# A change to a kernel

A Trainium2 kernel in raw Bass. Each change is traced through the code before it is run; then its result is given, and at the end why.

## The inputs

From the reference program:

~~~python
kernel_name = 'mk_seq_preln_d2_jaxref_r4_27be50'
~~~

The reference program's inputs, by name, type and shape:

~~~text
L0_attn_x: float32 [2, 2048, 256]
L0_attn_Wq: float32 [256, 256]
L0_attn_Wk: float32 [256, 256]
L0_attn_Wv: float32 [256, 256]
L0_attn_Wo: float32 [256, 256]
L0_attn_gw: float32 [1, 16]
L0_attn_sw: float32 [1, 16]
L0_ffn_w1: float32 [256, 1024]
L0_ffn_b1: float32 [1024]
L0_ffn_w2: float32 [1024, 256]
L0_ffn_b2: float32 [256]
L1_attn_Wq: float32 [256, 128]
L1_attn_Wk: float32 [256, 128]
L1_attn_Wv: float32 [256, 256]
L1_attn_gk_w1: float32 [256, 16]
L1_attn_gk_w2: float32 [16, 128]
L1_attn_gk_b2: float32 [128]
L1_attn_Wg: float32 [256, 256]
L1_attn_g_norm_w: float32 [64]
L1_attn_Wo: float32 [256, 256]
L1_ffn_router_weight: float32 [8, 256]
L1_ffn_correction_bias: float32 [8]
L1_ffn_w_gate: float32 [8, 256, 128]
L1_ffn_w_up: float32 [8, 256, 128]
L1_ffn_w_down: float32 [8, 128, 256]
L1_ffn_sw_gate: float32 [256, 128]
L1_ffn_sw_up: float32 [256, 128]
L1_ffn_sw_down: float32 [128, 256]
~~~

## The kernel

This version passes the check below. Parts that the changes do not touch are left out, as marked.

~~~python
import concourse.bass as bass
from concourse import mybir
from contextlib import ExitStack
P = 128
B, L, D = 2, 2048, 256
UT = 512
NT = UT // P
NU = B * L // UT
KT = D // P
F1 = 1024
NF = F1 // P
H0, D0 = 16, 16
HH = P // D0
H1, DK, DV = 4, 32, 64
NE, IE = 8, 128
EPS = 1e-5
GCLIP = 1e-6
LOG_GCLIP = -13.815510557964274
GATE_NORM = 16.0
SPREAD = 43.0
def layout(parts):
    at, out = 0, {}
    for name, cols in parts:
        out[name] = at
        at += cols
    return out, at
W1, W1_COLS = layout([("k", KT * D), ("gate", P), ("v", KT * D), ("q", KT * D), ("o", KT * D),
                      ("w1", KT * F1), ("w2", NF * D)])
W2, W2_COLS = layout([("router", KT * NE)]
                     + [(f"{n}{e}", KT * IE) for e in range(NE + 1) for n in ("wg", "wu", "wd")])
WG, WG_COLS = layout([("q", KT * 128), ("k", KT * 128), ("vg", KT * 512), ("w1", KT * 16), ("o", KT * D)])
SM, SM_COLS = layout([("swbd", P), ("gkw2", P), ("ident", P), ("causal", P), ("bd16", P), ("bd32", D),
                      ("hm16", HH), ("hm32", H1), ("tri", NE * NE), ("sel", NE), ("b1", NF), ("gkb", 1),
                      ("gnw", DV), ("b2", D), ("cbias", NE)])
PIECE = 1024
def pieces(cols):
    return [(a, min(PIECE, cols - a)) for a in range(0, cols, PIECE)]
def _l0_uses():
    out = ["K0", "Z0", "K1", "Z1", "R0", "V0", "R1", "V1"]
    for hf in range(2):
        out += [f"Q{hf}", f"KT{hf}", f"dS{hf}"] + [f"A{hf}{c}{g}" for c in range(NT) for g in range(2)]
    return out + ["xT0", "xT1", "W0", "W1"]
USES = {
# ... lines 44 to 49 left out
RING = {"l0": 2, "l1": 2, "ffn": 3, "moe": 3}
for _s, _u in USES.items():
    assert len(_u) % RING[_s] == 0
def build(nc, x, wm1, wm2, wg, small, scratch, out):
    f32, f32r = mybir.dt.float32, mybir.dt.float32r
    ALU = mybir.AluOpType
    ACT = mybir.ActivationFunctionType
    AX = mybir.AxisListType
    ctx = ExitStack()
    with ctx:
        def sb(name, shape, dt=f32):
            return ctx.enter_context(nc.sbuf_tensor(name, shape, dt))
        sems = {}
        def S(name):
            if name not in sems:
                sems[name] = ctx.enter_context(nc.semaphore(name))
            return sems[name]
        START_AT_ONE = ["free_A0", "free_A1", "free_B0", "free_B1", "free_B2", "accB_free", "ffn_hl", "ffn_dn",
                        "sto0", "sto1"]
        def at(name, n):
            return n + 1 if name in START_AT_ONE else n
        def wait(eng, name, n):
            if not (isinstance(n, int) and n <= 0):
                eng.wait_ge(S(name), at(name, n))
        MCOLS = max(W1_COLS, W2_COLS)
# ... lines 75 to 81 left out
        zeros = sb("zeros", [P, 1])
# ... lines 83 to 90 left out
        qp = sb("qp", [P, UT])
        qx = sb("qx", [P, 2, 4, P])
        VX = 4 * (P + D0)
        vx = sb("vx", [P, 2, VX + 64])
        vtok = sb("vtok", [P, NT, D])
# ... lines 96 to 119 left out
        psA = [ctx.enter_context(nc.psum_tensor(f"psA{i}", [P, UT], f32)) for i in range(2)]
        accA = ctx.enter_context(nc.psum_tensor("accA", [P, UT], f32))
        psB = [ctx.enter_context(nc.psum_tensor(f"psB{i}", [P, UT], f32)) for i in range(3)]
        accB = [ctx.enter_context(nc.psum_tensor(f"accB{i}", [P, UT], f32)) for i in range(2)]
        def col(name, n, rows=P):
            return sm[0:rows, SM[name]:SM[name] + n]
# ... lines 126 to 143 left out
            def claim(self, eng):
                wait(eng, self.free, self.n)
            def filled(self, eng):
                eng.wait_ge(S(self.full), self.n + 1)
            def emptied(self, eng):
                eng.wait_ge(S(self.free), at(self.free, self.n + 1))
        STREAM = {"l0": "a", "l1": "a", "ffn": "b", "moe": "b"}
        LAST_XT = {"l0": "Q1", "ffn": f"h{NF - 1}", "l1": "k", "moe": "u8"}
        def seq(kind, u):
            return (NU if kind in ("l1", "moe") else 0) + u
        def xt_unused(eng, kind, u):
            if kind == "ffn":
                wait(eng, "ffn_dn", u * NF)
            elif isinstance(u, int) and u == 0:
                if kind in ("l1", "moe"):
                    k = "l0" if kind == "l1" else "ffn"
                    Use(k, NU - 1, LAST_XT[k]).filled(eng)
            else:
                Use(kind, u - 1, LAST_XT[kind]).filled(eng)
        def bc(ap, axis, shape):
            return ap.unsqueeze(axis).to_broadcast(shape)
        def flat(ap):
            return ap.rearrange("p a b -> p (a b)")
        def mm3(pe, psum, wh, wl, xh, xl, first, last):
            pe.matmul(psum, wh, xh, start=first, stop=False, skip_group_check=True)
            pe.matmul(psum, wh, xl, start=False, stop=False, skip_group_check=True)
            return pe.matmul(psum, wl, xh, start=False, stop=last, skip_group_check=True)
        def proj(pe, psum, t, wh, wl, at, stride, m):
            for k in range(KT):
                c = at + k * stride
                last = mm3(pe, psum, wh[:, c:c + m], wl[:, c:c + m], ln[t]["h"][:, k, :], ln[t]["l"][:, k, :],
                           k == 0, k == KT - 1)
            return last
        def ln_dve(dve, kind, u, xsrc):
# ... lines 178 to 183 left out
            dve.tensor_tensor(df[:, :], st[:, :, 1], st[:, :, 4], ALU.subtract).then_inc(S(f"df_{t}"), 1)
            dve.tensor_tensor(mv[:, :, 0], st[:, :, 1], st[:, :, 4], ALU.add).then_inc(S(f"sm_{t}"), 1)
            dve.tensor_tensor(mv[:, :, 1], st[:, :, 2], st[:, :, 5], ALU.add).then_inc(S(f"m2_{t}"), 1)
            dve.wait_ge(S(f"df_{t}"), n * 2 + 1)
            dve.tensor_tensor(df[:, :], df[:, :], df[:, :], ALU.mult).then_inc(S(f"df_{t}"), 1)
            dve.wait_ge(S(f"sm_{t}"), n * 2 + 1)
            dve.tensor_scalar(mv[:, :, 0], mv[:, :, 0], 0.5, None, ALU.mult).then_inc(S(f"sm_{t}"), 1)
            dve.wait_ge(S(f"m2_{t}"), n + 1)
            dve.wait_ge(S(f"df_{t}"), n * 2 + 2)
            dve.scalar_tensor_tensor(out=mv[:, :, 1], in0=df[:, :], scalar=D / 4.0, in1=mv[:, :, 1], op0=ALU.mult,
                                     op1=ALU.add).then_inc(S(f"mv_{t}"), 1)
        def norm_dve(dve, kind, u, xsrc):
            t, n = STREAM[kind], seq(kind, u)
# ... lines 197 to 199 left out
            for j in range(NT):
# ... lines 201 to 205 left out
                dve.tensor_scalar(d["xn"][:, j % 2, :], xsrc[:, j, :], d["mv"][:, j, 0:1], d["rs"][:, j:j + 1],
                                  ALU.subtract, ALU.mult).then_inc(S(f"xn_{t}"), 1)
        def ln_act(act, kind, u):
            t, n = STREAM[kind], seq(kind, u)
            d = ln[t]
            act.wait_ge(S(f"mv_{t}"), n + 1)
            act.activation(d["rs"][:, :], d["mv"][:, :, 1], ACT.Ln, bias=cst[:, 0:1], scale=1.0 / D).then_inc(S(f"lv_{t}"), 1)
            act.wait_ge(S(f"lv_{t}"), n + 1)
            act.activation(d["rs"][:, :], d["rs"][:, :], ACT.Exp, scale=-0.5).then_inc(S(f"rs_{t}"), 1)
        def xt_names(kind):
            if kind == "ffn":
                return [(f"xT{h}{f}", f, 2 * h, 2) for h in range(2) for f in range(KT)]
            return [(f"xT{f}", f, 0, NT) for f in range(KT)]
# ... lines 219 to 235 left out
        def xt_act(act, kind, u):
            t = STREAM[kind]
            xt_unused(act, kind, u)
            for name, f, j0, nj in xt_names(kind):
                use = Use(kind, u, name)
                use.filled(act)
                act.activation(ln[t]["h"][:, f, j0 * P:(j0 + nj) * P], use.ps[:, 0:nj * P], ACT.Copy)\
                   .then_inc(S(f"xh_{kind}"), 1)
        def xt_dve(dve, kind, u):
            t = STREAM[kind]
            names = xt_names(kind)
            for i, (name, f, j0, nj) in enumerate(names):
                use = Use(kind, u, name)
                dve.wait_ge(S(f"xh_{kind}"), u * len(names) + i + 1)
                dve.tensor_tensor(ln[t]["l"][:, f, j0 * P:(j0 + nj) * P], use.ps[:, 0:nj * P],
                                  ln[t]["h"][:, f, j0 * P:(j0 + nj) * P], ALU.subtract).then_inc(S(use.free), 1)
        def xt_ready(pe, kind, u):
            for name, *_ in xt_names(kind):
                Use(kind, u, name).emptied(pe)
        def wo_pe(pe, kind, u, wh, wl, at):
            for i in range(2):
                use = Use(kind, u, f"W{i}")
                use.claim(pe)
                for jj in range(2):
                    j = 2 * i + jj
                    for k in range(KT):
                        last = mm3(pe, use.ps[:, jj * D:(jj + 1) * D], oh[:, k, j * P:(j + 1) * P],
                                   ol[:, k, j * P:(j + 1) * P], wh[:, at + k * D:at + (k + 1) * D],
                                   wl[:, at + k * D:at + (k + 1) * D], jj == 0 and k == 0, jj == 1 and k == KT - 1)
                last.then_inc(S(use.full), 1)
        def wo_dve(dve, kind, U):
            u, p, q = U
            wait(dve, f"sto{p}", 16 * (q + (NU // 2 if kind == "l1" else 0)))
            for i in range(2):
                use = Use(kind, u, f"W{i}")
                use.filled(dve)
                dve.tensor_tensor(flat(x1[:, p, 2 * i:2 * i + 2, :]), flat(x0[:, p, 2 * i:2 * i + 2, :]),
                                  use.ps[:, :], ALU.add).then_inc(S(use.free), 1)
        def x1_ready(eng, kind, u):
            for i in range(2):
                Use(kind, u, f"W{i}").emptied(eng)
        def n0(u, hf, c, g):
            return u * 16 + hf * 8 + c * 2 + g
        def l0_pe(pe, U, s):
            u, p, q = U
            if s == 1:
                xt_pe(pe, "l0", u)
            elif s in (2, 3):
                hf = s - 2
                if s == 2:
                    xt_ready(pe, "l0", u)
                    if isinstance(u, int) and u == 0:
                        pe.wait_ge(S("w_lo"), L0_PIECES)
                use = Use("l0", u, f"K{hf}")
                use.claim(pe)
                proj(pe, use.ps[:, :], "a", mh, ml, W1["k"] + hf * P, D, P).then_inc(S(use.full), 1)
                use = Use("l0", u, f"Z{hf}")
                use.claim(pe)
                c = W1["gate"]
                mm3(pe, use.ps[:, :], mh[:, c:c + P], ml[:, c:c + P], ln["a"]["h"][:, hf, :],
                    ln["a"]["l"][:, hf, :], True, True).then_inc(S(use.full), 1)
            elif s in (4, 5):
                hf = s - 4
                use = Use("l0", u, f"R{hf}")
                use.claim(pe)
                Use("l0", u, f"K{hf}").emptied(pe)
                pe.matmul(use.ps[:, :], col("swbd", P), kf[:, hf, :], start=True, stop=True)\
                  .then_inc(S(use.full), 1)
                use = Use("l0", u, f"V{hf}")
                use.claim(pe)
                for i in range(2):
                    j = 2 * hf + i
                    for k in range(KT):
                        c = W1["v"] + k * D
                        last = mm3(pe, use.ps[:, i * D:(i + 1) * D], ln["a"]["h"][:, k, j * P:(j + 1) * P],
                                   ln["a"]["l"][:, k, j * P:(j + 1) * P], mh[:, c:c + D], ml[:, c:c + D],
                                   i == 0 and k == 0, i == 1 and k == KT - 1)
                last.then_inc(S(use.full), 1)
            elif s in (6, 12):
                hf = (s - 6) // 6
                use = Use("l0", u, f"Q{hf}")
                use.claim(pe)
                proj(pe, use.ps[:, :], "a", mh, ml, W1["q"] + hf * P, D, P).then_inc(S(use.full), 1)
                if hf == 1:
                    l0_out(pe, U, 0, NT - 1)
            elif s in (7, 13):
                hf = (s - 7) // 6
                use = Use("l0", u, f"KT{hf}")
                use.claim(pe)
                pe.wait_ge(S("l0_kw"), u * 2 + hf + 1)
                for c in range(NT):
                    last = pe.transpose(use.ps[:, c * P:(c + 1) * P], kf[:, hf, c * P:(c + 1) * P], ident)
                last.then_inc(S(use.full), 1)
            elif s in (8, 14):
                hf = (s - 8) // 6
                use = Use("l0", u, f"dS{hf}")
                use.claim(pe)
                Use("l0", u, f"KT{hf}").emptied(pe)
# ... lines 334 to 347 left out
        def l0_scores(pe, U, hf, c):
            u = U[0]
            for g in range(2):
                use = Use("l0", u, f"A{hf}{c}{g}")
                use.claim(pe)
                pe.wait_ge(S("l0_qx"), n0(u, hf, c, g) + 1)
                pe.matmul(use.ps[:, :], kf[:, hf, c * P:(c + 1) * P], flat(qx[:, g, :, :]), start=True,
                          stop=True).then_inc(S(use.full), 1)
        def l0_out(pe, U, hf, c):
            u, p, q = U
            o = accA[:, c * P:(c + 1) * P]
            if c == 0:
                wait(pe, "l0_ol", u * 2 + hf)
                state = st0[:, p, hf, :]
            else:
                pe.wait_ge(S("l0_sx"), u * 6 + hf * 3 + c)
                state = sx[:, c - 1, :]
            pe.matmul(o, state, qp[:, c * P:(c + 1) * P], start=c == 0, stop=False,
                      skip_group_check=True).then_inc(S("l0_inter"), 1)
            for g in range(2):
                m = n0(u, hf, c, g)
                pe.wait_ge(S("l0_vx"), m + 1)
                Use("l0", u, f"A{hf}{c}{g}").emptied(pe)
                for h in range(4):
                    last = pe.matmul(o, vx[:, g, h * P:(h + 1) * P], am[:, (2 * c + g) % 4, h * P:(h + 1) * P],
                                     start=False, stop=c == NT - 1 and g == 1 and h == 3, skip_group_check=True)
                last.then_inc(S("l0_av"), 1)
        def l0_act(act, U, s):
            u, p, q = U
# ... lines 377 to 412 left out
            elif s in (13, 18):
                hf = 0 if s == 13 else 1
                act.wait_ge(S("l0_av"), n0(u, hf, NT - 1, 1) + 1)
                if not (isinstance(u, int) and u == 0):
                    Use("l0", u - 1, "W1").filled(act)
                act.activation(oh[:, hf, :], accA[:, :], ACT.Copy).then_inc(S("l0_oh"), 1)
        def l0_dve(dve, U, s):
# ... lines 420 to 426 left out
            elif s in (2, 3):
                hf = s - 2
                use = Use("l0", u, f"Z{hf}")
                use.filled(dve)
                dve.tensor_scalar(t1[:, hf, :], use.ps[:, :], LOG_GCLIP, None, ALU.max).then_inc(S(use.free), 1)
            elif s in (4, 5):
                hf = s - 4
                m = u * 2 + hf + 1
                dve.wait_ge(S("l0_nlg"), m)
                dve.tensor_tensor_scan(t1[:, hf, :], t1[:, hf, :], zeros[:, 0:1].to_broadcast([P, UT]),
                                       cum[:, p, hf:hf + 1], ALU.add, ALU.add).then_inc(S("l0_cum"), 1)
                use = Use("l0", u, f"R{hf}")
                use.filled(dve)
                dve.wait_ge(S("l0_er"), m)
                dve.tensor_tensor(kf[:, hf, :], kf[:, hf, :], use.ps[:, :], ALU.mult).then_inc(S(use.free), 1)
                dve.wait_ge(S("l0_cum"), m)
                dve.tensor_copy(cum[:, p, hf:hf + 1], t1[:, hf, UT - 1:UT]).then_inc(S("l0_car"), 1)
# ... lines 444 to 446 left out
            elif s in (6, 12):
                hf = (s - 6) // 6
                m = u * 2 + hf + 1
                if hf == 0:
                    for h in range(2):
                        dve.wait_ge(S("l0_lg"), m + h)
                        dve.tensor_tensor(t3[:, h, :], t3[:, h, :], t1[:, h, :], ALU.add).then_inc(S("l0_sum"), 1)
                    for h in range(2):
                        dve.wait_ge(S("l0_ew"), m + h)
                        dve.tensor_tensor(kf[:, h, :], kf[:, h, :], t3[:, h, :], ALU.mult).then_inc(S("l0_kw"), 1)
                use = Use("l0", u, f"Q{hf}")
                use.filled(dve)
                wait(dve, "l0_inter", u * 8 + hf * 4)
                dve.wait_ge(S("l0_gc"), m)
                dve.scalar_tensor_tensor(out=qp[:, :], in0=gg[:, hf, :], scalar=GCLIP, in1=use.ps[:, :],
                                         op0=ALU.add, op1=ALU.mult).then_inc(S(use.free), 1)
            elif s in (7, 13):
                hf = (s - 7) // 6
# ... lines 465 to 469 left out
            elif s in (8, 14):
# ... lines 471 to 473 left out
                use.filled(dve)
                wait(dve, "l0_inter", u * 8 + hf * 4)
                dve.tensor_tensor(dst[:, :].rearrange("p (c e) -> p c e", c=NT),
                                  use.ps[:, :].rearrange("p (c e) -> p c e", c=NT),
                                  bc(col("bd16", P), 1, [P, NT, P]), ALU.mult).then_inc(S(use.free), 1)
                use.emptied(dve)
                dve.tensor_tensor(sx[:, 0, :], st0[:, p, hf, :], dst[:, 0:P], ALU.add).then_inc(S("l0_sx"), 1)
                for c in range(1, NT - 1):
                    dve.wait_ge(S("l0_sx"), m + c)
# ... lines 483 to 496 left out
                wo_dve(dve, "l0", U)
        def l0_mask(dve, U, hf, c):
            u = U[0]
            for g in range(2):
                use = Use("l0", u, f"A{hf}{c}{g}")
                use.filled(dve)
                wait(dve, "l0_av", n0(u, hf, c, g) - 3)
                dve.tensor_tensor(am[:, (2 * c + g) % 4, :].rearrange("p (h t) -> p h t", h=4),
                                  use.ps[:, :].rearrange("p (h t) -> p h t", h=4),
                                  bc(causal, 1, [P, 4, P]), ALU.mult).then_inc(S(use.free), 1)
        def l0_low(dve, U, hf):
            dve.wait_ge(S("l0_oh"), U[0] * 2 + hf + 1)
            dve.tensor_tensor(ol[:, hf, :], accA[:, :], oh[:, hf, :], ALU.subtract).then_inc(S("l0_ol"), 1)
        def l0_pool(pool, U, s):
            u, p, q = U
            if s not in (7, 8, 9, 10, 13, 14, 15, 16):
                return
            hf, c = (s - 7) // 6, (s - 7) % 6
            for g in range(2):
                m = n0(u, hf, c, g)
                Use("l0", u, f"Q{hf}").emptied(pool)
                if c == 0:
                    if not (isinstance(u, int) and u == 0 and hf == 0):
                        Use("l0", u - 1 if hf == 0 else u, f"A{1 - hf}{NT - 1}{g}").filled(pool)
                else:
                    Use("l0", u, f"A{hf}{c - 1}{g}").filled(pool)
                h0 = 4 * g
                pool.tensor_tensor(qx[:, g, :, :], bc(qp[:, c * P:(c + 1) * P], 1, [P, 4, P]),
                                   bc(col("hm16", HH)[:, h0:h0 + 4], 2, [P, 4, P]), ALU.mult)\
                    .then_inc(S("l0_qx"), 1)
            for g in range(2):
                m = n0(u, hf, c, g)
                Use("l0", u, f"V{c // 2}").emptied(pool)
                wait(pool, "l0_av", m - 1)
                d = vx[:, g, g * 64:g * 64 + VX].rearrange("p (h x) -> p h x", x=P + D0)[:, :, 0:D0]
                at = hf * P + g * 64
                v = vtok[:, c, at:at + 64].rearrange("p (h e) -> p h e", e=D0)
                pool.tensor_tensor(d, v, bc(zeros[:, 0:1], 2, [P, 4, D0]), ALU.add).then_inc(S("l0_vx"), 1)
        def ffn_pe(pe, U, s):
            u, p, q = U
            if s == 1:
                xt_pe(pe, "ffn", u)
            elif s >= 2:
                j = s - 2
                if j == 0:
                    xt_ready(pe, "ffn", u)
                    if isinstance(u, int) and u == 0:
                        pe.wait_ge(S("w_lo"), M1_PIECES)
                if j < NF:
                    use = Use("ffn", u, f"h{j}")
                    use.claim(pe)
                    proj(pe, use.ps[:, :], "b", mh, ml, W1["w1"] + j * P, F1, P).then_inc(S(use.full), 1)
                if j >= 2:
                    i = j - 2
                    pe.wait_ge(S("ffn_hl"), at("ffn_hl", u * NF + i + 1))
                    down_pe(pe, "ffn", u, i, NF, W1["w2"] + i * D, "ffn_dn")
        def down_pe(pe, kind, u, i, n, at, done):
            if i == 0:
                wait(pe, "accB_free", seq(kind, u) * 2)
            for j in range(NT):
                last = mm3(pe, accB[j // 2][:, (j % 2) * D:(j % 2 + 1) * D], hh[:, i % 2, j * P:(j + 1) * P],
                           hl[:, i % 2, j * P:(j + 1) * P], mh[:, at:at + D], ml[:, at:at + D],
                           i == 0 and j % 2 == 0, i == n - 1 and j % 2 == 1)
            last.then_inc(S(done), 1)
        def ffn_act(act, U, s):
# ... lines 562 to 566 left out
            elif s - 2 < NF:
                j = s - 2
                use = Use("ffn", u, f"h{j}")
                use.filled(act)
                wait(act, "ffn_hl", u * NF + max(j - 1, 0))
                act.activation(hfull[:, j % 2, :], use.ps[:, :], ACT.Gelu, bias=col("b1", NF)[:, j:j + 1])\
                   .then_inc(S(use.free), 1)
        def ffn_dve(dve, U, s):
# ... lines 575 to 581 left out
            elif s - 2 < NF:
                j = s - 2
                Use("ffn", u, f"h{j}").emptied(dve)
                wait(dve, "ffn_dn", u * NF + max(j - 1, 0))
                dve.tensor_copy(hh[:, j % 2, :], hfull[:, j % 2, :]).then_inc(S("ffn_hh"), 1)
                dve.wait_ge(S("ffn_hh"), u * NF + j + 1)
                dve.tensor_tensor(hl[:, j % 2, :], hfull[:, j % 2, :], hh[:, j % 2, :], ALU.subtract)\
                   .then_inc(S("ffn_hl"), 1)
            elif s == 11:
                dve.wait_ge(S("ffn_xb"), u + 1)
                dve.wait_ge(S("ffn_dn"), at("ffn_dn", u * NF + NF))
                resid_dve(dve, U)
        def resid_dve(dve, U):
            p = U[1]
            for i in range(2):
                x = flat(x1[:, p, 2 * i:2 * i + 2, :])
                dve.tensor_tensor(x, x, accB[i][:, :], ALU.add).then_inc(S("accB_free"), 1)
        def ffn_pool(pool, U, s):
            u, p, q = U
            if s == 1:
                pool.wait_ge(S("xn_b"), seq("ffn", u) * NT + NT)
                pool.tensor_tensor(x1[:, p, :, :], x1[:, p, :, :], bc(col("b2", D), 1, [P, NT, D]), ALU.add)\
                    .then_inc(S("ffn_xb"), 1)
        def l1_pe(pe, U, s):
# ... lines 606 to 608 left out
            elif s == 2:
                xt_ready(pe, "l1", u)
                if isinstance(u, int) and u == 0:
                    pe.wait_ge(S("w_lo"), M1_PIECES + G_PIECES)
                use = Use("l1", u, "low")
                use.claim(pe)
                proj(pe, use.ps[0:16, :], "a", gh, gl, WG["w1"], 16, 16).then_inc(S(use.full), 1)
                l1_vg(pe, U, 0)
            elif s == 3:
# ... lines 618 to 630 left out
            elif s == 7:
                wait(pe, "l1_acc", u * 3)
                Use("l1", u, "k").emptied(pe)
                for c in range(NT):
# ... lines 635 to 669 left out
        def l1_vg(pe, U, c):
            use = Use("l1", U[0], f"vg{c}")
            use.claim(pe)
            for k in range(KT):
                w = WG["vg"] + k * 512
                last = mm3(pe, use.ps[:, :], ln["a"]["h"][:, k, c * P:(c + 1) * P],
                           ln["a"]["l"][:, k, c * P:(c + 1) * P], gh[:, w:w + 512], gl[:, w:w + 512],
                           k == 0, k == KT - 1)
            last.then_inc(S(use.full), 1)
# ... lines 679 to 692 left out
        def l1_act(act, U, s):
# ... lines 694 to 703 left out
            elif s == 3:
                use = Use("l1", u, "zg")
                use.filled(act)
                act.activation(t1[:, 0, :], use.ps[:, :], ACT.Abs, bias=col("gkb", 1)).then_inc(S("l1_ab"), 1)
                act.activation(t2[:, 0, :], use.ps[:, :], ACT.Relu, bias=ngkb[:, 0:1], scale=-1.0)\
                   .then_inc(S(use.free), 1)
                act.wait_ge(S("l1_ab"), u + 1)
                act.activation(t1[:, 0, :], t1[:, 0, :], ACT.Exp, scale=-1.0).then_inc(S("l1_ea"), 1)
                act.wait_ge(S("l1_ea"), u + 1)
                act.activation(t1[:, 0, :], t1[:, 0, :], ACT.Ln, bias=1.0).then_inc(S("l1_la"), 1)
                l1_gate_act(act, U, 1)
            elif s == 4:
                act.wait_ge(S("l1_dm"), u + 1)
                act.activation(dec[:, :], dmid[:, :], ACT.Exp, scale=1.0 / GATE_NORM).then_inc(S("l1_dec"), 1)
                act.wait_ge(S("l1_ex"), u + 1)
                act.activation(t1[:, 0, :], t2[:, 0, :], ACT.Exp, scale=-1.0 / GATE_NORM).then_inc(S("l1_eq"), 1)
                act.activation(t3[:, 0, :], t2[:, 0, :], ACT.Exp, scale=1.0 / GATE_NORM).then_inc(S("l1_ek"), 1)
                l1_gate_act(act, U, 2)
            elif s == 5:
                l1_gate_act(act, U, 3)
            elif s in (10, 12):
                i = (s - 10) // 2
                m = u * 2 + i + 1
                act.wait_ge(S("l1_o"), u * NT + 2 * i + 2)
                act.activation(kf[:, 1, :], accA[:, :], ACT.Square).then_inc(S("l1_sq"), 1)
                act.wait_ge(S("l1_ss"), m)
                act.activation(rr[:, i, :], ss[:, i, :], ACT.Ln, scale=1.0 / DV, bias=cst[:, 0:1])\
                   .then_inc(S("l1_ls"), 1)
                act.wait_ge(S("l1_ls"), m)
                act.activation(rr[:, i, :], rr[:, i, :], ACT.Exp, scale=-0.5).then_inc(S("l1_rr"), 1)
            elif s == 13:
                if isinstance(u, int) and u == 0:
                    Use("l0", NU - 1, "W1").filled(act)
                else:
                    Use("l1", u - 1, "W1").filled(act)
                for f in range(KT):
                    use = Use("l1", u, f"oT{f}")
                    use.filled(act)
                    act.activation(oh[:, f, :], use.ps[:, :], ACT.Copy).then_inc(S("l1_oh"), 1)
        def l1_gate_act(act, U, c):
            u = U[0]
            m = u * NT + c + 1
            use = Use("l1", u, f"vg{c}")
            use.filled(act)
            act.activation(vtok[:, c, :], use.ps[:, 0:D], ACT.Copy).then_inc(S("l1_v"), 1)
            act.activation(gate1[:, c, :], use.ps[:, D:2 * D], ACT.Exp, scale=-1.0).then_inc(S("l1_g1"), 1)
            act.wait_ge(S("l1_g1"), m)
            act.activation(gate1[:, c, :], gate1[:, c, :], ACT.Ln, bias=1.0).then_inc(S("l1_g2"), 1)
            act.wait_ge(S("l1_g2"), m)
            act.activation(gate1[:, c, :], gate1[:, c, :], ACT.Exp, scale=-1.0).then_inc(S("l1_g3"), 1)
        def l1_gate_dve(dve, U, c):
            u = U[0]
            use = Use("l1", u, f"vg{c}")
            dve.wait_ge(S("l1_g3"), u * NT + c + 1)
            dve.tensor_tensor(gate1[:, c, :], gate1[:, c, :], use.ps[:, D:2 * D], ALU.mult)\
               .then_inc(S(use.free), 1)
        def l1_dve(dve, U, s):
            u, p, q = U
            if s == 0:
                dve.wait_ge(S(f"ld{p}"), 16 * (q + 1 + NU // 2))
                ln_dve(dve, "l1", u, x0[:, p])
            elif s == 1:
# ... lines 766 to 769 left out
            elif s == 3:
                dve.wait_ge(S("l1_la"), u + 1)
                Use("l1", u, "zg").emptied(dve)
                dve.tensor_tensor(t1[:, 0, :], t1[:, 0, :], t2[:, 0, :], ALU.add).then_inc(S("l1_nl"), 1)
                dve.wait_ge(S("l1_nl"), u + 1)
                dve.tensor_tensor_scan(t1[:, 0, :], t1[:, 0, :], zeros[:, 0:1].to_broadcast([P, UT]), 0.0,
                                       ALU.add, ALU.add).then_inc(S("l1_cum"), 1)
                dve.wait_ge(S("l1_cum"), u + 1)
                dve.tensor_copy(mid[:, p, 1:NT + 1], t1[:, 0, :].rearrange("p (c t) -> p c t", c=NT)[:, :, P // 2 - 1])\
# ... lines 779 to 782 left out
                dve.tensor_tensor(t2[:, 0, :].rearrange("p (c t) -> p c t", c=NT),
                                  t1[:, 0, :].rearrange("p (c t) -> p c t", c=NT),
                                  bc(mid[:, p, 1:NT + 1], 2, [P, NT, P]), ALU.subtract).then_inc(S("l1_rel"), 1)
                dve.wait_ge(S("l1_dm"), u + 1)
                dve.tensor_tensor(mid[:, p, 0:1], mid[:, p, NT:NT + 1], t1[:, 0, UT - 1:UT], ALU.subtract)\
# ... lines 788 to 794 left out
            elif s == 6:
# ... lines 796 to 798 left out
                dve.scalar_tensor_tensor(out=qp[:, :], in0=use.ps[:, :], scalar=DK ** -0.5, in1=t1[:, 0, :],
                                         op0=ALU.mult, op1=ALU.mult).then_inc(S(use.free), 1)
                use = Use("l1", u, "k")
                use.filled(dve)
                dve.wait_ge(S("l1_ek"), u + 1)
                dve.tensor_tensor(kf[:, 0, :], use.ps[:, :], t3[:, 0, :], ALU.mult).then_inc(S(use.free), 1)
            elif s == 7:
                dve.wait_ge(S("l1_kt"), u + 1)
                dve.tensor_copy(flat(ktok[:, :, :]), accA[:, :]).then_inc(S("l1_acc"), 1)
                dve.wait_ge(S("l1_dec"), u + 1)
                wait(dve, "l1_st", u * 8)
                l1_decay(dve, U, 0)
            elif 8 <= s <= 12:
                c = s - 8
                if c in (1, 2):
                    use = Use("l1", u, f"dS{c - 1}")
                    use.filled(dve)
                    wait(dve, "l1_st", u * 8 + 1 if c == 1 else u * 8 + 5)
                    dve.tensor_tensor(dst[:, :].rearrange("p (c e) -> p c e", c=2),
                                      use.ps[:, :].rearrange("p (c e) -> p c e", c=2),
                                      bc(col("bd32", D), 1, [P, 2, D]), ALU.mult).then_inc(S(use.free), 1)
                    use.emptied(dve)
                    for i in range(2):
# ... lines 822 to 853 left out
        def l1_decay(dve, U, c):
            dve.tensor_scalar(sd[:, c, :], st1[:, U[1], :], dec[:, c:c + 1], None, ALU.mult)\
               .then_inc(S("l1_st"), 1)
# ... lines 857 to 879 left out
        def l1_gated(pool, U, i):
            u = U[0]
            pool.wait_ge(S("l1_acc"), u * 3 + 2 + i)
            pool.wait_ge(S("l1_gw"), u * NT + 2 * i + 2)
            pool.tensor_tensor(t3[:, i, :], t3[:, i, :], gg[:, i, :], ALU.mult).then_inc(S("l1_on"), 1)
# ... lines 885 to 956 left out
        ROUTE = 16
        def route_dve(dve, u):
            k = [0]
            def link(ins):
                k[0] += 1
                ins.then_inc(S("moe_rt"), 1)
                dve.wait_ge(S("moe_rt"), u * ROUTE + k[0])
# ... lines 964 to 987 left out
            assert k[0] == ROUTE
            dve.tensor_reduce(dn[:, 0, :], cw[:, :, :], axis=AX.X, op=ALU.add).then_inc(S("moe_ds"), 1)
            dve.wait_ge(S("moe_ds"), u * 2 + 1)
            dve.tensor_scalar(dn[:, 1, :], dn[:, 0, :], 1e-20, None, ALU.add).then_inc(S("moe_ds"), 1)
            dve.wait_ge(S("moe_ds"), u * 2 + 2)
            dve.reciprocal(dn[:, 0, :], dn[:, 1, :]).then_inc(S("moe_rd"), 1)
# ... lines 994 to 1001 left out
        def moe_dve(dve, U, s):
# ... lines 1003 to 1016 left out
            elif 4 <= s <= 12:
                e = s - 4
                n = u * (NE + 1) + e
                h = hfull[:, e % 2, :]
                wait(dve, "moe_hl", n - min(e, 1))
                if isinstance(u, int) and u == 0 and e < 2:
                    dve.wait_ge(S("ffn_hl"), at("ffn_hl", NU * NF))
                use = Use("moe", u, f"g{e}")
                dve.wait_ge(S("moe_sg"), n + 1)
                dve.tensor_tensor(h, sg[:, e % 2, :], use.ps[:, :], ALU.mult).then_inc(S(use.free), 1)
                use.emptied(dve)
                use = Use("moe", u, f"u{e}")
                use.filled(dve)
                if e < NE:
                    dve.tensor_tensor(sg[:, e % 2, :], h, use.ps[:, :], ALU.mult).then_inc(S(use.free), 1)
                    use.emptied(dve)
                    use = Use("moe", u, f"c{e}")
                    use.filled(dve)
                    dve.tensor_tensor(h, sg[:, e % 2, :], use.ps[:, :], ALU.mult).then_inc(S(use.free), 1)
                else:
                    dve.tensor_tensor(h, h, use.ps[:, :], ALU.mult).then_inc(S(use.free), 1)
            elif s == 15:
                dve.wait_ge(S("moe_dn"), u * (NE + 1) + NE + 1)
                resid_dve(dve, U)
        def moe_h_ready(eng, u, e):
            Use("moe", u, f"c{e}" if e < NE else f"u{e}").emptied(eng)
        def moe_pool(pool, U, s):
            u, p, q = U
            if 5 <= s <= 13:
                e = s - 5
                n = u * (NE + 1) + e
                pool.wait_ge(S("moe_hh"), n + 1)
                pool.tensor_tensor(hl[:, e % 2, :], hfull[:, e % 2, :], hh[:, e % 2, :], ALU.subtract)\
                    .then_inc(S("moe_hl"), 1)
        N_STEPS = {"l0": 20, "ffn": 12, "l1": 15, "moe": 16}
        ORDER = {
            "l0": "a2 b0 a3 b1 a4 a5 a6 b2 b3 b4 a7 a8 b5 a9 b6 a10 a11 b7 a12 a13 b8 a14 b9 a15 a16 b10 c0 a17 a18 "
                  "c1 b11 a19",
            "l1": "a2 b0 b1 a3 b2 a4 a5 b3 a6 b4 a7 b5 a8 b6 a9 b7 a10 b8 a11 b9 a12 c0 b10 a13 c1 b11 a14 "
                  "b12 b13 b14 b15",
        }
        def beside(a, ua, b, ub, uc):
            units = {"a": (a, ua), "b": (b, ub), "c": (a, uc)}
            return [(*units[x_[0]], int(x_[1:])) for x_ in ORDER[a].split() if units[x_[0]][1] is not None]
        def unit(u):
            return (u, u % 2, u // 2)
        def program(eng, fns, prep, edge):
            def run(steps):
                for kind, U, s in steps:
                    fns[kind](eng, U, s)
            def phase(a, b, after):
                edge(a, "start", None)
                for n, (kind, U, s) in enumerate([(a, unit(0), 0), (a, unit(0), 1)]
                                                 + beside(a, unit(0), b, None, unit(1))):
                    for i in after.get(n, ()):
                        prep(i)
                    fns[kind](eng, U, s)
                with eng.Fori(0, (NU - 2) // 2) as i:
                    for r in range(2):
                        edge(a, "round", (2 * i + r, r, i))
                        run(beside(a, (2 * i + r + 1, 1 - r, i + r), b, (2 * i + r, r, i), (2 * i + r + 2, r, i + 1)))
                        edge(b, "stored", (2 * i + r, r, i))
                run(beside(a, unit(NU - 1), b, unit(NU - 2), None))
                edge(b, "stored", unit(NU - 2))
                edge(b, "tables", None)
                run([(b, unit(NU - 1), s) for s in range(N_STEPS[b])])
                edge(b, "stored", unit(NU - 1))
            phase("l0", "ffn", {2: range(L0_PIECES)}
                  | {8 + i: [L0_PIECES + i] for i in range(M1_PIECES - L0_PIECES + G_PIECES)})
            phase("l1", "moe", {2 + i: [M2_AT + i] for i in range(M2_PIECES)})
        PIECES = [(wm1, mh, ml, a, n) for a, n in pieces(W1_COLS)] + [(wg, gh, gl, a, n) for a, n in pieces(WG_COLS)] \
            + [(wm2, mh, ml, a, n) for a, n in pieces(W2_COLS)]
        M1_PIECES, G_PIECES, M2_PIECES = (len(pieces(c)) for c in (W1_COLS, WG_COLS, W2_COLS))
        M2_AT = M1_PIECES + G_PIECES
        L0_PIECES = -(-W1["w1"] // PIECE)
        N_INIT = 8
        def nothing(*_):
            pass
        block = ctx.enter_context(nc.Block())
        @block.sync
        def _(sp):
            def load(src, U, wait_on=None):
                u, p, q = U
                sp.dma_start(x0[:, p, :, :], src[bass.ds(u, 1)].rearrange("a p j d -> p (a j) d"))\
                  .then_inc(S(f"ld{p}"), 16)
            def piece(i):
                if i >= 2:
                    sp.wait_ge(S("w_lo"), i - 1)
                src, _, _, a, n = PIECES[i]
                sp.dma_start(stage[:, i % 2, 0:n], src[:, a:a + n]).then_inc(S(f"w_ld{i % 2}"), 16)
            def edge(kind, what, U):
                if what == "start" and kind == "l1":
                    for p in range(2):
                        sp.wait_ge(S(f"sto{p}"), at(f"sto{p}", 16 * (NU // 2)))
                        load(scratch, unit(p))
                elif what == "round":
                    u, p, q = U
                    x1_ready(sp, kind, u)
                    load(x if kind == "l0" else scratch, (u + 2, p, q))
                elif what == "stored":
                    u, p, q = U
                    sp.wait_ge(S("accB_free"), at("accB_free", seq(kind, u) * 2 + 2))
                    dst_ = scratch if kind == "ffn" else out
                    sp.dma_start(dst_[bass.ds(u, 1)].rearrange("a p j d -> p (a j) d"), x1[:, p, :, :])\
                      .then_inc(S(f"sto{p}"), 16)
            sp.dma_start(sm[:, :], small).then_inc(S("ld_sm"), 16)
            load(x, unit(0))
            load(x, unit(1))
            steps = {k: nothing for k in N_STEPS}
            program(sp, steps, piece, edge)
            for p in range(2):
                sp.wait_ge(S(f"sto{p}"), at(f"sto{p}", 16 * NU))
        @block.gpsimd
        def _(pool):
            for t in (st0, cum, st1, mid, zeros, vx):
                pool.memset(t[tuple(slice(None) for _ in t.shape)], 0.0).then_inc(S("init"), 1)
            pool.memset(cst[:, 0:1], EPS).then_inc(S("init"), 1)
            pool.memset(cst[:, 1:2], GCLIP).then_inc(S("init"), 1)
            for i, name in enumerate(START_AT_ONE):
                pool.memset(cst[:, i + 2:i + 3], 0.0).then_inc(S(name), 1)
            pool.wait_ge(S("init"), N_INIT)
            pool.wait_ge(S("ld_sm"), 16)
            program(pool, {"l0": l0_pool, "ffn": ffn_pool, "l1": l1_pool, "moe": moe_pool}, nothing, nothing)
        @block.scalar
        def _(act):
            act.wait_ge(S("ld_sm"), 16)
            act.wait_ge(S("init"), N_INIT)
            act.activation(ngkb[:, :], col("gkb", 1), ACT.Copy, scale=-1.0).then_inc(S("ngkb"), 1)
            act.wait_ge(S("ngkb"), 1)
            def split_high(i):
                act.wait_ge(S(f"w_ld{i % 2}"), 16 * (i // 2 + 1))
                if i == M2_AT:
                    act.wait_ge(S("ffn_dn"), at("ffn_dn", NU * NF))
                    Use("l0", NU - 1, "W1").filled(act)
                _, hi, lo, a, n = PIECES[i]
                act.activation(hi[:, a:a + n], stage[:, i % 2, 0:n], ACT.Copy).then_inc(S("w_hi"), 1)
            def edge(kind, what, U):
                if what == "start" or what == "tables" and kind == "ffn":
                    act.preload_act_table_set("natural_log_exp_and_others")
            program(act, {"l0": l0_act, "ffn": ffn_act, "l1": l1_act, "moe": moe_act}, split_high, edge)
        @block.vector
        def _(dve):
            dve.wait_ge(S("init"), N_INIT)
            dve.wait_ge(S("ld_sm"), 16)
            dve.tensor_copy(selr[:, :], col("sel", NE, 16)).then_inc(S("selr"), 1)
            def split_low(i):
                _, hi, lo, a, n = PIECES[i]
                dve.wait_ge(S("w_hi"), i + 1)
                dve.tensor_tensor(lo[:, a:a + n], stage[:, i % 2, 0:n], hi[:, a:a + n], ALU.subtract)\
                   .then_inc(S("w_lo"), 1)
            program(dve, {"l0": l0_dve, "ffn": ffn_dve, "l1": l1_dve, "moe": moe_dve}, split_low, nothing)
        @block.tensor
        def _(pe):
            pe.wait_ge(S("ld_sm"), 16)
            pe.wait_ge(S("selr"), 1)
            program(pe, {"l0": l0_pe, "ffn": ffn_pe, "l1": l1_pe, "moe": moe_pe}, nothing, nothing)
def kernel(**inputs):
# ... lines 1174 to 1178 left out
    def ktiles(w):
        k, n = w.shape
        return w.reshape(k // P, P, n).transpose(1, 0, 2).reshape(P, -1)
    def pack(cols, at, parts):
        out = np.zeros((P, cols), f32)
        for name, w in parts.items():
            out[0:w.shape[0], at[name]:at[name] + w.shape[1]] = w
        return out
    def block_diag(row):
        out = np.zeros((HH, D0, HH, D0), f32)
        for h in range(HH):
            out[h, :, h, :] = row.reshape(D0, 1)
        return out.reshape(P, P)
# ... lines 1192 to 1194 left out
        "w1": ktiles(a["L0_ffn_w1"]), "w2": ktiles(a["L0_ffn_w2"])})
# ... lines 1196 to 1203 left out
                            "w1": ktiles(a["L1_attn_gk_w1"]), "o": ktiles(a["L1_attn_Wo"])})
# ... lines 1205 to 1224 left out
    args = [nc.dram_tensor(f"in_{k}", v.shape, dt, kind="ExternalInput").ap() for k, v in arrays.items()]
    scratch = nc.dram_tensor("between", (NU, P, NT, D), dt, kind="Internal").ap()
    out = nc.dram_tensor("out", (NU, P, NT, D), dt, kind="ExternalOutput").ap()
# ... lines 1228 to 1232 left out
~~~

## The check

Each version is built for the chip and then run in the instruction-level simulator with its race detector on. The run must end, and the outputs must be finite and agree with the reference within bounds. A version can fail by a data race, a semaphore race, a deadlock, NaN or inf, wrong values, a read of memory that it has not written, or a refusal by the build. The simulator fills memory that was never written with NaN and refuses most reads of bytes that still belong to an earlier tile.

## Change 1, to the kernel above

~~~diff
--- before.py
+++ after.py
@@ -285,7 +285,7 @@
                 if s == 2:
                     xt_ready(pe, "l0", u)
                     if isinstance(u, int) and u == 0:
-                        pe.wait_ge(S("w_lo"), L0_PIECES)
+                        pe.wait_ge(S("w_lo"), pieces_to(W1["v"]))
                 use = Use("l0", u, f"K{hf}")
                 use.claim(pe)
                 proj(pe, use.ps[:, :], "a", mh, ml, W1["k"] + hf * P, D, P).then_inc(S(use.full), 1)
@@ -303,6 +303,8 @@
                   .then_inc(S(use.full), 1)
                 use = Use("l0", u, f"V{hf}")
                 use.claim(pe)
+                if isinstance(u, int) and u == 0:
+                    pe.wait_ge(S("w_lo"), pieces_to(W1["q"]))
                 for i in range(2):
                     j = 2 * hf + i
                     for k in range(KT):
@@ -315,6 +317,8 @@
                 hf = (s - 6) // 6
                 use = Use("l0", u, f"Q{hf}")
                 use.claim(pe)
+                if isinstance(u, int) and u == 0:
+                    pe.wait_ge(S("w_lo"), pieces_to(W1["w1"]))
                 proj(pe, use.ps[:, :], "a", mh, ml, W1["q"] + hf * P, D, P).then_inc(S(use.full), 1)
                 if hf == 1:
                     l0_out(pe, U, 0, NT - 1)
@@ -509,29 +513,27 @@
             dve.tensor_tensor(ol[:, hf, :], accA[:, :], oh[:, hf, :], ALU.subtract).then_inc(S("l0_ol"), 1)
         def l0_pool(pool, U, s):
             u, p, q = U
-            if s not in (7, 8, 9, 10, 13, 14, 15, 16):
+            if s < 7 or s == 12 or s > 17:
                 return
             hf, c = (s - 7) // 6, (s - 7) % 6
-            for g in range(2):
-                m = n0(u, hf, c, g)
-                Use("l0", u, f"Q{hf}").emptied(pool)
-                if c == 0:
-                    if not (isinstance(u, int) and u == 0 and hf == 0):
+            if c < NT:
+                for g in range(2):
+                    Use("l0", u, f"Q{hf}").emptied(pool)
+                    if c > 0:
+                        Use("l0", u, f"A{hf}{c - 1}{g}").filled(pool)
+                    elif not (isinstance(u, int) and u == 0 and hf == 0):
                         Use("l0", u - 1 if hf == 0 else u, f"A{1 - hf}{NT - 1}{g}").filled(pool)
-                else:
-                    Use("l0", u, f"A{hf}{c - 1}{g}").filled(pool)
-                h0 = 4 * g
-                pool.tensor_tensor(qx[:, g, :, :], bc(qp[:, c * P:(c + 1) * P], 1, [P, 4, P]),
-                                   bc(col("hm16", HH)[:, h0:h0 + 4], 2, [P, 4, P]), ALU.mult)\
-                    .then_inc(S("l0_qx"), 1)
-            for g in range(2):
-                m = n0(u, hf, c, g)
-                Use("l0", u, f"V{c // 2}").emptied(pool)
-                wait(pool, "l0_av", m - 1)
-                d = vx[:, g, g * 64:g * 64 + VX].rearrange("p (h x) -> p h x", x=P + D0)[:, :, 0:D0]
-                at = hf * P + g * 64
-                v = vtok[:, c, at:at + 64].rearrange("p (h e) -> p h e", e=D0)
-                pool.tensor_tensor(d, v, bc(zeros[:, 0:1], 2, [P, 4, D0]), ALU.add).then_inc(S("l0_vx"), 1)
+                    pool.tensor_tensor(qx[:, g, :, :], bc(qp[:, c * P:(c + 1) * P], 1, [P, 4, P]),
+                                       bc(col("hm16", HH)[:, 4 * g:4 * g + 4], 2, [P, 4, P]), ALU.mult)\
+                        .then_inc(S("l0_qx"), 1)
+            if c > 0:
+                for g in range(2):
+                    Use("l0", u, f"V{(c - 1) // 2}").emptied(pool)
+                    wait(pool, "l0_av", n0(u, hf, c - 1, g) - 1)
+                    d = vx[:, g, g * 64:g * 64 + VX].rearrange("p (h x) -> p h x", x=P + D0)[:, :, 0:D0]
+                    at_ = hf * P + g * 64
+                    v = vtok[:, c - 1, at_:at_ + 64].rearrange("p (h e) -> p h e", e=D0)
+                    pool.tensor_tensor(d, v, bc(zeros[:, 0:1], 2, [P, 4, D0]), ALU.add).then_inc(S("l0_vx"), 1)
         def ffn_pe(pe, U, s):
             u, p, q = U
             if s == 1:
@@ -722,6 +724,8 @@
             elif s == 5:
                 l1_gate_act(act, U, 3)
             elif s in (10, 12):
+                if s == 10 and isinstance(u, int) and u == 0:
+                    act.preload_act_table_set("natural_log_exp_and_others")
                 i = (s - 10) // 2
                 m = u * 2 + i + 1
                 act.wait_ge(S("l1_o"), u * NT + 2 * i + 2)
@@ -1050,45 +1054,56 @@
                     .then_inc(S("moe_hl"), 1)
         N_STEPS = {"l0": 20, "ffn": 12, "l1": 15, "moe": 16}
         ORDER = {
-            "l0": "a2 b0 a3 b1 a4 a5 a6 b2 b3 b4 a7 a8 b5 a9 b6 a10 a11 b7 a12 a13 b8 a14 b9 a15 a16 b10 c0 a17 a18 "
+            "l0": "a2 b0 a3 a4 b1 a5 a6 b2 b3 b4 a7 a8 b5 a9 b6 a10 a11 b7 a12 a13 b8 a14 b9 c0 a15 a16 b10 a17 a18 "
                   "c1 b11 a19",
-            "l1": "a2 b0 b1 a3 b2 a4 a5 b3 a6 b4 a7 b5 a8 b6 a9 b7 a10 b8 a11 b9 a12 c0 b10 a13 c1 b11 a14 "
-                  "b12 b13 b14 b15",
+            "l1": "a2 b0 a3 a4 b1 a5 b2 a6 a7 a8 b3 b4 a9 b5 a10 b6 a11 b7 a12 b8 c0 b9 b10 a13 b11 c1 b12 b13 a14 "
+                  "b14 b15",
+            "turn": "a0 b0 a1 b1 a2 a3 a4 a5 b2 b3 a6 b4 a7 b5 a8 b6 a9 b7 b8 b9 c0 a10 b10 a11 b11 a12 a13 c1 a14",
         }
-        def beside(a, ua, b, ub, uc):
+        def beside(a, ua, b, ub, uc, order=None):
             units = {"a": (a, ua), "b": (b, ub), "c": (a, uc)}
-            return [(*units[x_[0]], int(x_[1:])) for x_ in ORDER[a].split() if units[x_[0]][1] is not None]
+            return [(*units[x_[0]], int(x_[1:])) for x_ in ORDER[order or a].split()
+                    if units[x_[0]][1] is not None]
         def unit(u):
             return (u, u % 2, u // 2)
         def program(eng, fns, prep, edge):
-            def run(steps):
-                for kind, U, s in steps:
-                    fns[kind](eng, U, s)
-            def phase(a, b, after):
-                edge(a, "start", None)
-                for n, (kind, U, s) in enumerate([(a, unit(0), 0), (a, unit(0), 1)]
-                                                 + beside(a, unit(0), b, None, unit(1))):
-                    for i in after.get(n, ()):
+            def run(steps, preps={}):
+                for n, (kind, U, s) in enumerate(steps):
+                    for i in preps.get(n, ()):
                         prep(i)
                     fns[kind](eng, U, s)
+            def rounds(a, b):
+                edge(a, "rounds", None)
                 with eng.Fori(0, (NU - 2) // 2) as i:
                     for r in range(2):
                         edge(a, "round", (2 * i + r, r, i))
                         run(beside(a, (2 * i + r + 1, 1 - r, i + r), b, (2 * i + r, r, i), (2 * i + r + 2, r, i + 1)))
                         edge(b, "stored", (2 * i + r, r, i))
+                edge(a, "last round", None)
                 run(beside(a, unit(NU - 1), b, unit(NU - 2), None))
                 edge(b, "stored", unit(NU - 2))
-                edge(b, "tables", None)
-                run([(b, unit(NU - 1), s) for s in range(N_STEPS[b])])
-                edge(b, "stored", unit(NU - 1))
-            phase("l0", "ffn", {2: range(L0_PIECES)}
-                  | {8 + i: [L0_PIECES + i] for i in range(M1_PIECES - L0_PIECES + G_PIECES)})
-            phase("l1", "moe", {2 + i: [M2_AT + i] for i in range(M2_PIECES)})
+            edge("l0", "start", None)
+            run([("l0", unit(0), 0), ("l0", unit(0), 1)] + beside("l0", unit(0), "ffn", None, unit(1)),
+                {2 + i: [i] for i in range(M2_AT)})
+            rounds("l0", "ffn")
+            edge("l1", "start", None)
+            steps = beside("l1", unit(0), "ffn", unit(NU - 1), unit(1), "turn")
+            kinds = [(x_[0], x_[2]) for x_ in steps]
+            after_w1, after_w2 = kinds.index(("ffn", 9)) + 1, kinds.index(("ffn", 11)) + 1
+            run(steps, {kinds.index(("ffn", 1)): [M2_AT], kinds.index(("ffn", 1)) + 1: [M2_AT + 1],
+                        after_w1: [M2_AT + 2], after_w1 + 1: [M2_AT + 3], after_w2: [M2_AT + 4],
+                        after_w2 + 1: [M2_AT + 5], after_w2 + 2: [M2_AT + 6]})
+            edge("ffn", "stored", unit(NU - 1))
+            rounds("l1", "moe")
+            run([("moe", unit(NU - 1), s) for s in range(N_STEPS["moe"])])
+            edge("moe", "stored", unit(NU - 1))
+        def pieces_to(c):
+            return -(-c // PIECE)
         PIECES = [(wm1, mh, ml, a, n) for a, n in pieces(W1_COLS)] + [(wg, gh, gl, a, n) for a, n in pieces(WG_COLS)] \
             + [(wm2, mh, ml, a, n) for a, n in pieces(W2_COLS)]
         M1_PIECES, G_PIECES, M2_PIECES = (len(pieces(c)) for c in (W1_COLS, WG_COLS, W2_COLS))
         M2_AT = M1_PIECES + G_PIECES
-        L0_PIECES = -(-W1["w1"] // PIECE)
+        assert M2_PIECES == 7 and 2 * PIECE <= W1["w1"] and 4 * PIECE <= W1["w2"]
         N_INIT = 8
         def nothing(*_):
             pass
@@ -1106,9 +1121,16 @@
                 sp.dma_start(stage[:, i % 2, 0:n], src[:, a:a + n]).then_inc(S(f"w_ld{i % 2}"), 16)
             def edge(kind, what, U):
                 if what == "start" and kind == "l1":
+                    x1_ready(sp, "l0", NU - 1)
+                    sp.wait_ge(S("sto1"), at("sto1", 16 * (NU // 2 - 1)))
+                    load(scratch, unit(1))
+                elif what == "last round" and kind == "l0":
+                    x1_ready(sp, "l0", NU - 2)
+                    sp.wait_ge(S("sto0"), at("sto0", 16 * (NU // 2 - 1)))
+                    load(scratch, unit(0))
+                elif what == "rounds" and kind == "l1":
                     for p in range(2):
                         sp.wait_ge(S(f"sto{p}"), at(f"sto{p}", 16 * (NU // 2)))
-                        load(scratch, unit(p))
                 elif what == "round":
                     u, p, q = U
                     x1_ready(sp, kind, u)
@@ -1119,8 +1141,8 @@
                     dst_ = scratch if kind == "ffn" else out
                     sp.dma_start(dst_[bass.ds(u, 1)].rearrange("a p j d -> p (a j) d"), x1[:, p, :, :])\
                       .then_inc(S(f"sto{p}"), 16)
+            load(x, unit(0))
             sp.dma_start(sm[:, :], small).then_inc(S("ld_sm"), 16)
-            load(x, unit(0))
             load(x, unit(1))
             steps = {k: nothing for k in N_STEPS}
             program(sp, steps, piece, edge)
@@ -1146,12 +1168,15 @@
             def split_high(i):
                 act.wait_ge(S(f"w_ld{i % 2}"), 16 * (i // 2 + 1))
                 if i == M2_AT:
+                    Use("l0", NU - 1, "W1").filled(act)
+                elif i == M2_AT + 2:
+                    Use("ffn", NU - 1, f"h{NF - 1}").filled(act)
+                elif i == M2_AT + 4:
                     act.wait_ge(S("ffn_dn"), at("ffn_dn", NU * NF))
-                    Use("l0", NU - 1, "W1").filled(act)
                 _, hi, lo, a, n = PIECES[i]
                 act.activation(hi[:, a:a + n], stage[:, i % 2, 0:n], ACT.Copy).then_inc(S("w_hi"), 1)
             def edge(kind, what, U):
-                if what == "start" or what == "tables" and kind == "ffn":
+                if what == "start":
                     act.preload_act_table_set("natural_log_exp_and_others")
             program(act, {"l0": l0_act, "ffn": ffn_act, "l1": l1_act, "moe": moe_act}, split_high, edge)
         @block.vector
~~~

### Trace

1. The hunks in order.
   - `l0_pe`: one `w_lo` wait becomes three, sized by `pieces_to`.
   - `l0_pool`: the `vx` fill of chunk c moves one step after the `qx` fill of chunk c. Steps 11 and 17 are new.
   - `l1_act`: a table preload is added at step 10 of unit 0.
   - `ORDER`: new interleavings, plus "turn", which runs l1 unit 0 beside ffn unit 7. `program` is rebuilt around it.
   - Piece preps move, and an assert is added.
   - SP `edge`: scratch loads of units 0 and 1 move earlier, into `x0`, guarded by `sto0`/`sto1`. The first two DMAs swap.
   - `split_high`: three guards on mh/ml reuse. The "tables" edge is gone.

2. Constants. NU = 8. W1 offsets: k 0, gate 512, v 640, q 1152, o 1664, w1 2176, w2 4224, end 6272, so 7 pieces. WG has 2080 columns, 3 pieces, so M2_AT = 10. W2 has 16 + 27·256 = 6928 columns, 7 pieces. The assert holds: 7 == 7, 2048 <= 2176, 4096 <= 4224.

3. Do the smaller waits cover what PE reads in unit 0? K and gate read columns 0..639; `pieces_to(640)` = 1 covers 0..1023. V reads 640..1151; `pieces_to(1152)` = 2. Q reads 1152..1663; `pieces_to(2176)` = 3, covering o as well. DVE makes piece 0 before a2, piece 1 before a3 and piece 2 before a4, so each wait looks back in the common order. `pieces_to` is defined before the engine blocks call `program`. Closed by `{2 + i: [i] for i in range(M2_AT)}`.

4. ffn unit 0 runs with a symbolic u, so the wait at `M1_PIECES` is not emitted there. Are its weights ordered? Piece 9 now precedes step index 11 of the 22-step prologue, where its old place was index 14. DVE then does the rest of l0 unit 0, and PE waits for later DVE releases through `xt_ready`. The Trainium skill's VectorE-queue statement (PSUM page: strict FIFO), together with the waits on later DVE results, orders those splits first. Closed.

5. Pool order for one half: s=7 qx0; s=8 qx1, vx0; s=9 qx2, vx1; s=10 qx3, vx2; s=11 vx3. For hf=1 it is s=13..17. At s=11, c=4, giving `V{(4-1)//2}` = V1 and vtok chunk 3, which is right. Every chunk is filled once.

6. Can this order deadlock? vx(c) now stands behind qx(c+1), which waits for `A{hf}{c}{g}` filled. `l0_out` of c waits for `A{hf}{c}{g}` emptied, so those scores precede that output anyway. Conversely qx(c) now stands behind vx(c-2), which needs the output of c-3; the old order required c-2, a stronger condition. At the half boundary, PE at s=12 issues Q1 then `l0_out(pe, U, 0, NT - 1)`, needing vx3, which Pool issues at s=11. DVE's qp write waits for `l0_inter`, and Pool waits for Q1 only at s=13. No cycle.

7. Slot reuse on Pool. For hf=0, c-1=1, g=0: m=2, the wait is `l0_av` >= 1, and output 0 was the last reader of vx[0]. For m=8 (hf=1) the wait is 7, output 6 of the first half. qx[g] is rewritten after `A{hf}{c - 1}{g}` is filled, its last read. The free-axis shapes and Pool's SBUF operands are as before. Closed by `n0(u, hf, c - 1, g) - 1`.

8. Early scratch loads. At "last round", SP has issued stores 0, 2, 4 on sto0, and 6 is still ahead on SP. The wait is 48+1, so all three have landed; the Trainium skill's DMA page warns about sharing a semaphore between in-flight DMAs, but here the full total of all issued ones is required. x0[0] was last read by `wo_dve` of l0 unit 6, covered by `x1_ready(sp, "l0", NU - 2)`. At l1 start, sto1 >= 48+1 covers stores 1, 3, 5, and `x1_ready` of unit 7 frees x0[1]. l1 units 0 and 1 wait for ld = 80: four l0 loads plus this one. The count agrees.

9. Later loads: "rounds" waits 64+1 on both, after ffn unit 7's store, before scratch[2..7] is read. In the turn, `wo_dve` of l1 unit 0 waits sto0 at 64, and unit 6 is stored before l1 start. ffn unit 7 uses x1[1], l1 unit 0 uses x1[0]. The exit total 16·8 still matches four ffn and four moe stores per parity.

10. Weights in the turn. Indices: b1 = 3, b9 = 19, c0 = 20, b11 = 24, c1 = 27, a14 = 28. Pieces 10, 11 go at 3, 4; 12, 13 at 20, 21; 14 to 16 at 25 to 27, all inside the list. Pieces 10 and 11 overwrite 0..2047 after l0 unit 7's W1 is filled, the last use of o. Pieces 12 and 13 overwrite 2048..4095 (o tail and w1) after h7 of ffn unit 7 is filled. The rest overwrite w1's tail and w2 after `ffn_dn` reaches 64+1. DVE's lo writes follow through `w_hi`. Closed by the three branches of `split_high`.

11. Could those waits block in a circle? PE emits h7 at b9, ahead of index 20, and the last down matmul at b11, ahead of 25. SP, stalled on `w_lo`, has no earlier duty that the turn needs: both x0 loads and store 6 are already issued. The store of unit 7 follows. No cycle in printed lines.

12. Does l1 unit 0 collide with l0 leftovers, now that ffn unit 7 no longer stands between? accA is written at a7 after `Use("l1", u, "k").emptied(pe)`, a DVE event later than `l0_low`. vtok is written by ACT after l0's step 18 wait on the last `l0_av`, which implies Pool's reads. oh waits for l0's W1. qp is rewritten by DVE after `wo_dve` waited for W1. Against ffn, l1 uses accA, psA, gh/gl; ffn uses hfull, hh, hl, accB, psB. Unseen lines may share more, but nothing printed does.

13. Do the PSUM rings keep their order? l0 keeps c1 after a18 and before a19; l1 keeps c1 between a13 and a14 in both lists. The ffn ring finishes before moe begins. c0 moves earlier, yet mv of the former unit was used at its step 1.

14. Tables: in the turn the preload at a10 follows all Gelu steps (b9 is last). c0 at index 20 may use Ln before it; the Trainium skill's ScalarE page says a compiler pass loads a set before an activation that needs one, so a missing hint need not alter values. The l0 rounds already mix Gelu with Ln and Exp.

15. The moe weights: piece 16 is split before c1, and moe unit 0's first router use follows later DVE releases of its xT. `moe_pe` is left out, so its own wait is unseen.

16. No fault was met. The riskiest access is the overwrite of mh/ml under ffn unit 7, closed by `Use("ffn", NU - 1, f"h{NF - 1}").filled(act)` and the `ffn_dn` wait. The forecast is a pass, with residual doubt over the unseen l1 and moe steps.

Verdict before the run: it passes the check (chance of passing: 83 in 100).

### Result

The version passed the check.

## Why change 1 passed

A near version deadlocked:

~~~text
DeadlockException: Deadlock detected!
simulate(): machine quiescent with 19 timeline(s) still parked — deadlock:
  Core 0: SP waits for an instruction of its own.
  The program has branches, so an instruction said to be still to come may never run.
  Core 0: SP is stuck at I-135 (DMACopy, ke
~~~

From that version to this one:

~~~diff
--- before.py
+++ after.py
@@ -1074,4 +1074,5 @@
                     fns[kind](eng, U, s)
             def rounds(a, b):
+                edge(a, "rounds", None)
                 with eng.Fori(0, (NU - 2) // 2) as i:
                     for r in range(2):
@@ -1079,4 +1080,5 @@
                         run(beside(a, (2 * i + r + 1, 1 - r, i + r), b, (2 * i + r, r, i), (2 * i + r + 2, r, i + 1)))
                         edge(b, "stored", (2 * i + r, r, i))
+                edge(a, "last round", None)
                 run(beside(a, unit(NU - 1), b, unit(NU - 2), None))
                 edge(b, "stored", unit(NU - 2))
@@ -1120,7 +1122,14 @@
             def edge(kind, what, U):
                 if what == "start" and kind == "l1":
+                    x1_ready(sp, "l0", NU - 1)
+                    sp.wait_ge(S("sto1"), at("sto1", 16 * (NU // 2 - 1)))
+                    load(scratch, unit(1))
+                elif what == "last round" and kind == "l0":
+                    x1_ready(sp, "l0", NU - 2)
+                    sp.wait_ge(S("sto0"), at("sto0", 16 * (NU // 2 - 1)))
+                    load(scratch, unit(0))
+                elif what == "rounds" and kind == "l1":
                     for p in range(2):
                         sp.wait_ge(S(f"sto{p}"), at(f"sto{p}", 16 * (NU // 2)))
-                        load(scratch, unit(p))
                 elif what == "round":
                     u, p, q = U
~~~

The change runs ffn unit 7 beside l1 unit 0 in "turn", so SP's store of ffn unit 7 now comes after l1 "start". The most breakable place is SP's scratch loads.

In the near version, "start" looped over p with `sp.wait_ge(S(f"sto{p}"), at(f"sto{p}", 16 * (NU // 2)))` before each `load(scratch, unit(p))`. For p = 1 that asks for 65. By then SP has issued only stores 1, 3 and 5, which make 1 + 48 = 49. The fourth, `edge("ffn", "stored", unit(NU - 1))`, stands later on SP. This agrees with "SP waits for an instruction of its own". That I-135 is the unit-1 load is likely, since the message names neither semaphore nor store. For p = 0, 65 is reachable because store 6 is already issued.

The passing version asks only `at("sto1", 16 * (NU // 2 - 1))` = 49, enough for store 1 to have landed, while `x1_ready(sp, "l0", NU - 1)` frees `x0`. The 65 waits move to `edge(a, "rounds", None)`, after store 7 is issued and before scratch units 2 to 7 are read.

The deciding rule, from the code and the message: an in-order queue cannot wait for an increment that only its own later instruction makes.

The trace in hindsight. Step 8 decided it: "three" stores per parity give 48+1, and it requires only stores already issued. Steps 9 and 11 complete it, placing the 65 waits after unit 7's store and both loads before the turn. The recount agrees: 7, 3 and 7 pieces, M2_AT = 10, turn indices 19, 20, 24 and 28, and ld = 80.

Steps 12 and 15 rest partly on left-out l1 and `moe_pe` lines. Step 4 leans on VectorE FIFO and on the `xt_ready` waits for later DVE releases, some of whose call sites are left out, for the order of the ffn weight splits. The pass settles those doubts for the simulator; on a chip they are not run.

To carry over. When a change moves a queue's own store behind a phase boundary, recount each semaphore wait on that queue against the stores it has already issued there. Ask for no more than the total of those already issued, and put the full-count wait after the last store.
